# A change to a kernel

A Trainium2 kernel in raw Bass. Each change is traced through the code before it is run; then its result is given, and at the end why.

## The inputs

From the reference program:

~~~python
kernel_name = 'mk_xattn_ffn_d2_seqx_r8_cf6c20'
~~~

The reference program's inputs, by name, type and shape:

~~~text
x: float32 [2, 512, 128]
ctx_1024: float32 [2, 77, 128]
L0_xattn_Wqkv: float32 [384, 128]
L0_xattn_Wout: float32 [128, 128]
L0_xattn_b_out: float32 [128]
L0_xattn_Wgate: float32 [128, 128]
L0_xattn_b_gate: float32 [128]
L0_xattn_gamma: float32 [128]
L0_xattn_beta: float32 [128]
L0_ffn_Wg: float32 [128, 8]
L0_ffn_bg: float32 [8]
L0_ffn_W1: float32 [8, 128, 512]
L0_ffn_b1: float32 [8, 512]
L0_ffn_W2: float32 [8, 512, 128]
L0_ffn_b2: float32 [8, 128]
L1_xattn_W_Q: float32 [128, 128]
L1_xattn_b_Q: float32 [128]
L1_xattn_W_K: float32 [128, 128]
L1_xattn_b_K: float32 [128]
L1_xattn_W_V: float32 [128, 128]
L1_xattn_b_V: float32 [128]
L1_xattn_W_O: float32 [128, 128]
L1_xattn_b_O: float32 [128]
L1_ffn_router_w: float32 [8, 128]
L1_ffn_w1: float32 [8, 128, 512]
L1_ffn_w2: float32 [8, 512, 128]
~~~

## The kernel

This version passes the check below. Parts that the changes do not touch are left out, as marked.

~~~python
import numpy as np
import concourse.bass as bass
from concourse import mybir
from contextlib import ExitStack
B, T, D = 2, 512, 128
KV = 77
H, DH = 16, 8
P = 128
TILES = B * T // P
TB = T // P
KP = KV + 1
Q4 = 4
BN = 128
NEAR = P * BN // T + 2
LOW = 64
ST = 3 * H // Q4 * DH
GT = 2
GROUPS = TILES // GT
GQ = GT * P
UG = H // Q4
UNITS = UG * GROUPS
AHEAD = 2
RING = 4
E, K2 = 8, 2
FF = 512
FC = FF // P
SLOT = 384
SC = SLOT // P
PIECE = 2
PIECES = E // PIECE
RAWS = 3
NSLOT = E * SLOT
NPAIR = B * T * K2
ROW = D + 1
CAP_D = int(1.25 * B * T * K2 / E) + 1
EPS = 1e-5
SCALE = DH ** -0.5
GATE_DIV = float(np.float32(1.0) / np.float32(1.0 + 1e-6))
WARM_START = 13
WARM_SUM = 12
WARM_TAIL = [0, 2]
WARM_ROWS = [3, 3]
C_COS, C_SIN, C_MASK = 0, T, 2 * T
C_IOTA = C_MASK + Q4
C_PAIR = C_IOTA + E
C_BROW = C_PAIR + TILES * K2
C_BCOL = C_BROW + TB * KP
C_END = C_BCOL + TB * P
R_BOUT, R_BGATE, R_BO, R_BV, R_BG, R_B2 = 0, D, 2 * D, 3 * D, 4 * D, 4 * D + E
R_END = R_B2 + E * D
V_GAMMA, V_BETA, V_BOUT, V_BQ, V_BK, V_B1 = 0, 1, 2, 3, 4, 5
V_END = V_B1 + E * FC
W_FIRST = 5
W_NAMES = ["q0", "q0p", "k0", "k0p", "v0", "out0", "gate0", "q1", "k1", "v1", "o1"]
PE_STEPS = [dict(gate3=5, project=4, gate=7, turn=9, logits=10, ranks=11, next_context=8, next_parts=10,
                 next_keys=11, turn3=7, logits3=9, ranks3=10),
            dict(project=4, turn=7, logits=7, ranks=9)]
DVE_STEPS = [dict(attended=5, projected3=6, residual3=7, hidden3=9, projected=8, residual=9, hidden=10,
                  choose=12, slots=13, next_context=11, next_parts=13, next_keys=14, choose3=11, slots3=12),
             dict(attended=5, residual=7, hidden=8, choose=10, slots=11)]
ACT_STEPS = [dict(projected3=4, tanh3=5, projected=5, tanh=7, copies=8, turned=9),
             dict(copies=9, turned=7)]
POOL_STEPS = [dict(deviation=10, residual=12, send=15),
              dict(deviation=5, residual=7, send=10)]
PE_QUERIES = [[(-1, "tokens", 0), (-1, "queries", 0), (-1, "keys", 0), (-1, "tokens", 1), (-1, "tokens", 2),
# ... lines 66 to 70 left out
ACT_QUERIES = [[(-1, "tokens", 0), (-1, "keys", 0), (-1, "tokens", 1), (-1, "high", 0), (-1, "tokens", 2),
# ... lines 72 to 76 left out
DVE_QUERIES = [[(-1, "rotated", 0), (-1, "keys", 0), (-1, "rotated", 1), (-1, "stack", 0), (-1, "rotated", 2),
# ... lines 78 to 83 left out
WEIGHT_TURNS = [[6, 7, 8, 9], [3, 4, 5, 6]]
def at_turn(queries, turn):
    return [(name, g) for when, name, g in queries if when == turn]
def due(steps, u):
    for name, delay in steps.items():
        g, rest = divmod(u - delay - (UG - 1), UG)
        if name[-1] == "3":
            if u == UNITS - 1 + delay:
                yield name[:-1], GROUPS - 1
        elif rest == 0 and 0 <= g < GROUPS and not (g == GROUPS - 1 and name + "3" in steps):
            yield name, g
# ... lines 95 to 98 left out
    def weights(out):
        inv = BN / out
        at = (np.arange(out) + 0.5) * inv - 0.5
        w = np.maximum(0.0, 1.0 - np.abs(at[None, :] - np.arange(BN)[:, None]) / max(inv, 1.0))
        return w / w.sum(axis=0, keepdims=True)
# ... lines 104 to 128 left out
def two_block_kernel(nc, x, ctx, consts, sq, cols, rows, wg, wr, w1b, w2b, w1d, w2d, out):
    F32, BF16, U32 = mybir.dt.float32, mybir.dt.bfloat16, mybir.dt.uint32
    F32R = mybir.dt.float32r
    ALU = mybir.AluOpType
    ACT = mybir.ActivationFunctionType
    AX = mybir.AxisListType
    with ExitStack() as stack:
        def sb(name, shape, dt=F32):
            return stack.enter_context(nc.sbuf_tensor(name, shape, dt))
        def sem(name):
            return stack.enter_context(nc.semaphore(name))
        sent = [nc.dram_tensor(f"sent{m}", (NSLOT, ROW), F32, kind="Internal").ap() for m in range(2)]
        back = [nc.dram_tensor(f"back{m}", (NPAIR, D), F32, kind="Internal").ap() for m in range(2)]
        cst = sb("cst", [P, C_END])
        sqw = sb("sqw", [P, len(W_NAMES), D])
        col = sb("col", [P, V_END])
        row = sb("row", [P, R_END])
        router = sb("router", [P, 2, E])
        w1hi = sb("w1hi", [P, E, FF], F32R)
        w1lo = sb("w1lo", [P, E, FF], F32R)
        w2 = sb("w2", [P, E, FC, D])
        blank = sb("blank", [P, SC, ROW])
        identr = sb("identr", [P, P], F32R)
        ident = identr[:].bitcast(F32)
# ... lines 153 to 156 left out
        hidb = sb("hidb", [P, TILES, D])
        pairu = sb("pairu", [P, E, SC], U32)
        xres = sb("xres", [P, TILES, D])
        hid = sb("hid", [P, TILES, D])
# ... lines 161 to 210 left out
        wtok = sb("wtok", [P, TILES, K2])
        xe = sb("xe", [P, E, SC, ROW])
        xhi = sb("xhi", [P, 2, SLOT], F32R)
        xlo = sb("xlo", [P, 2, SLOT], F32R)
        hT = sb("hT", [P, 2, FC, SLOT])
        ye = probT[:].rearrange("p g h q -> p (g h q)")[:, 0:E * SC * D].rearrange("p (e c d) -> p e c d", e=E, c=SC)
        got = xe[:].rearrange("p e c d -> p (e c d)")[:, 0:TILES * K2 * D]\
            .rearrange("p (t k d) -> p t k d", t=TILES, k=K2)
        raw = hT[:].rearrange("p a f s -> p (a f s)").rearrange("p (n e f) -> p n e f", e=PIECE, f=FF)
        most = sb("most", [P, 1])
        mostu = sb("mostu", [P, 1], U32)
        wover = sb("wover", [P, TILES, E])
        overh = hT[:].rearrange("p a f s -> p (a f s)")[:, 0:FC * T].rearrange("p (f t) -> p f t", f=FC)
        ps = stack.enter_context(nc.psum_tensor("ps", [P, 8, 512], F32))
        BS, BK, BND, BMX, BY, BR = 0, 2, 4, 5, 6, 7
        STACK_BANKS = [BS, BK, BY, BY]
        def tokens_bank(g):
            return (BR, BND)[g % 2]
        def queries_bank(g):
            return (BY, BMX, BY, BND)[g]
        def weight(name):
            return sqw[:, W_NAMES.index(name), :]
# ... lines 233 to 306 left out
        s_silu = [sem(f"expert_silu{m}") for m in range(2)]
        s_down = [sem(f"expert_down{m}") for m in range(2)]
        s_ye = [sem(f"expert_out{m}") for m in range(2)]
        s_back = [sem(f"rows_back{m}") for m in range(2)]
        s_got = [sem(f"rows_gathered{t}") for t in range(TILES)]
# ... lines 312 to 319 left out
        CAP = [SLOT, CAP_D]
        EVEN = [c + c % 2 for c in CAP]
        def place(u):
            g, j = divmod(u, UG)
            return g // (GROUPS // B), GQ * g, j
        def stacked(g, i):
            return (qst[0:ST, 2 * i:2 * i + 2, GQ * g:GQ * g + GQ],
                    ps[0:ST, STACK_BANKS[g] + i, :].rearrange("p (j t) -> p j t", j=2))
        def chunk_rows(cap, c):
            return min(P, cap - P * c)
        def overflows(eng):
            eng.wait_ge(s_most, 1)
            return eng.If(eng.value_load(mostu[0:1, 0:1], min_val=0, max_val=B * T) > SLOT)
        block = stack.enter_context(nc.Block())
        @block.sync
        def _(sp):
            xt = x.rearrange("b (t p) d -> p (b t) d", p=P)
            sp.dma_start(ctxs[:], ctx.rearrange("b k d -> k b d")).then_inc(s_ctx, 16)
            for b in range(B):
                sp.dma_start(xres[:, TB * b:TB * b + TB, :], xt[:, TB * b:TB * b + TB, :]).then_inc(s_x[b], 16)
            square = sq.rearrange("p (n d) -> p n d", d=D)
            sp.dma_start(sqw[:, 0:W_FIRST, :], square[:, 0:W_FIRST, :]).then_inc(s_sq, 16)
            sp.dma_start(sqw[:, W_FIRST:, :], square[:, W_FIRST:, :]).then_inc(s_rows, 16)
            sp.dma_start(row[:], rows.broadcast_to([P, R_END])).then_inc(s_rows, 16)
            sp.dma_start(router[:, 0, :], wg).then_inc(s_rows, 16)
            sp.dma_start(router[:, 1, :], wr).then_inc(s_rows, 16)
            def blanks(m):
                for e in range(E):
                    sp.dma_start(sent[m][e * SLOT:(e + 1) * SLOT, :].rearrange("(c p) d -> p c d", p=P),
                                 blank[:]).then_inc(s_blank[m], 16)
                for n in range(TILES):
                    sp.dma_start(back[m][n * GQ:(n + 1) * GQ, :].rearrange("(c p) d -> p c d", p=P),
                                 blank[:, 0:K2, 0:D]).then_inc(s_blank[m], 16)
            def first_weights(m, k):
                if k >= RAWS:
                    sp.wait_ge(s_w1lo[m], k - RAWS + 1)
                w = (w1b, w1d)[m].rearrange("p (n e f) -> p n e f", e=PIECE, f=FF)
                sp.dma_start(raw[:, k % RAWS], w[:, k]).then_inc(s_w1[k], 16)
            sp.wait_ge(s_set, 2)
            blanks(0)
            for k in range(RAWS):
                first_weights(0, k)
            sp.dma_start(w2[:], w2b.rearrange("p (e c d) -> p e c d", e=E, c=FC)).then_inc(s_w2[0], 16)
            blanks(1)
            for k in range(RAWS, PIECES):
                first_weights(0, k)
            for m in range(2):
                sp.wait_ge(s_sent[m], 16 * NPAIR // P)
                for e in range(E):
                    if m == 1:
                        sp.wait_ge(s_pair[0], e + 1)
                        sp.wait_ge(s_xT[0], e + 1)
                    sp.dma_start(xe[:, e, :, :], sent[m][e * SLOT:(e + 1) * SLOT, :]
                                 .rearrange("(c p) d -> p c d", p=P)).then_inc(s_xe[e], 16)
                sp.wait_ge(s_back[m], 16 * E * SC)
                for g in range(GROUPS):
                    if m == 1:
                        sp.wait_ge(s_sum[0], GT * (g + 1))
                    sp.dma_start(got[:, GT * g:GT * g + GT, :, :],
                                 back[m][g * GQ * K2:(g + 1) * GQ * K2, :].rearrange("(t p k) d -> p t k d", p=P, k=K2))\
                      .then_inc(s_got[g], 16)
                if m == 0:
                    sp.wait_ge(s_down[0], E)
                    sp.wait_ge(s_sum[0], 1)
                    for k in range(RAWS):
                        first_weights(1, k)
                    sp.dma_start(w2[:], w2d.rearrange("p (e c d) -> p e c d", e=E, c=FC)).then_inc(s_w2[1], 16)
                    for k in range(RAWS, PIECES):
                        first_weights(1, k)
            ot = out.rearrange("b (t p) d -> p (b t) d", p=P)
            for g in range(GROUPS):
                sp.wait_ge(s_sum[1], GT * (g + 1))
                sp.dma_start(ot[:, GT * g:GT * g + GT, :], xres[:, GT * g:GT * g + GT, :]).then_inc(s_out, 16)
            sp.wait_ge(s_out, 16 * GROUPS)
        @block.gpsimd
        def _(pool):
            pool.memset(power[:], -0.5).then_inc(s_iset, 1)
            square = attT[:, 0, 0:P]
            pool.memset(square, 0.0).then_inc(s_iset, 1)
            pool.memset(tri[:], 1.0).then_inc(s_iset, 1)
            pool.memset(ones[:], 1.0).then_inc(s_iset, 1)
            pool.memset(onepad[:], 0.0).then_inc(s_iset, 1)
            pool.memset(vpad[:], 0.0).then_inc(s_iset, 1)
            pool.memset(one[:], 1.0).then_inc(s_iset, 1)
            pool.memset(sel[:].bitcast(F32), 0.0).then_inc(s_iset, 1)
            pool.memset(blank[:, :, 0:D], 0.0).then_inc(s_set, 1)
            pool.memset(blank[:, :, D:ROW], float(NPAIR)).then_inc(s_set, 1)
            pool.wait_ge(s_iset, 8)
            pool.affine_select(out=square, in_=square, compare_op=ALU.not_equal, fill=1.0, base=0,
                               pattern=[[-1, P]], channel_multiplier=1).then_inc(s_iset, 1)
            pool.wait_ge(s_iset, 9)
            pool.tensor_copy(identr[:], square).then_inc(s_set, 1)
            step = [0]
            def link(ins):
                step[0] += 1
                ins.then_inc(s_pool, 1)
                pool.wait_ge(s_pool, step[0])
            count = [0]
            def deviations(var, parts=P):
                count[0] += 1
                pool.wait_ge(s_var, count[0])
                link(pool.tensor_scalar_add(vare[0:parts, var], mv[0:parts, var, 1], EPS))
                pool.tensor_tensor(rstd[0:parts, var], vare[0:parts, var], power[0:parts, var],
                                   ALU.pow).then_inc(s_rstd, 1)
            def of_batch(b):
                return slice(TB * b, TB * b + TB)
            def of_group(g):
                return slice(GT * g, GT * g + GT)
            def send(m, g):
                pool.wait_ge(s_slot[m], g + 1)
                pool.wait_ge(s_hidk[m], g + 1)
                if g == 0:
                    pool.wait_ge(s_blank[m], 16 * (E + TILES))
                for t in range(GT * g, GT * g + GT):
                    for k in range(K2):
                        pool.indirect_dma_start(
                            sent[m], bass.IndirectOffsetOnAxis(ap=slotu[:, t, k:k + 1], axis=0),
                            hidk[:, t, k, :], None, bounds_check=NSLOT - 1, oob_is_err=False).then_inc(s_sent[m], 16)
            def residual(g):
                pool.wait_ge(s_hid[1], g + 1)
                pool.tensor_tensor(base[:, of_group(g), :], xres[:, of_group(g), :], hidk[:, of_group(g), 0, 0:D],
                                   ALU.add).then_inc(s_base, 1)
            def low_weights(m, k):
                pool.wait_ge(s_w1hi[m], k + 1)
                w = slice(PIECE * k, PIECE * k + PIECE)
                pool.tensor_tensor(w1lo[:, w, :], raw[:, k % RAWS], w1hi[:, w, :].bitcast(F32), ALU.subtract)\
                    .then_inc(s_w1lo[m], 1)
            def route(m):
                for u in range(UNITS + max(POOL_STEPS[m].values())):
                    if u in WEIGHT_TURNS[m]:
                        low_weights(m, WEIGHT_TURNS[m].index(u))
                    for name, g in due(POOL_STEPS[m], u):
                        if name == "deviation":
                            deviations(of_group(g))
                        elif name == "residual":
                            if m == 1:
                                residual(g)
                        else:
                            send(m, g)
            def give_back(m):
                for e in range(E):
                    pool.wait_ge(s_xe[e], 16 * (m + 1))
                    if m == 1:
                        pool.wait_ge(s_back[0], 16 * E * SC)
                    pool.tensor_copy(pairu[:, e, :], xe[:, e, :, D]).then_inc(s_pair[m], 1)
                for e in range(E):
                    pool.wait_ge(s_pair[m], e + 1)
                    pool.wait_ge(s_ye[m], e + 1)
                    for c in range(SC):
                        n = chunk_rows(CAP[m], c)
                        pool.indirect_dma_start(
                            back[m], bass.IndirectOffsetOnAxis(ap=pairu[0:n, e, c:c + 1], axis=0),
                            ye[0:n, e, c, :], None, bounds_check=NPAIR - 1, oob_is_err=False).then_inc(s_back[m], 16)
            def rotary_sum(g):
                pool.wait_ge(s_rope, g + 1)
                q = q32[:, g % 2, :]
                pool.tensor_tensor(q, q, ropeb[:, g % 2, :], ALU.add).then_inc(s_qsum, 1)
            def low_queries(g):
                pool.wait_ge(s_qhi, g + 1)
                if g >= 2:
                    pool.wait_ge(s_qrep, g - 1)
                pool.tensor_tensor(qlo[:, g % 2, :], q32[:, g % 2, :], qhi[:, g % 2, :].bitcast(F32), ALU.subtract)\
                    .then_inc(s_qlo, 1)
            deviations(slice(0, B), KV)
            for b in range(B):
                deviations(of_batch(b))
            pool.affine_select(out=tri[:], in_=tri[:], compare_op=ALU.is_gt, fill=0.0, base=0,
                               pattern=[[1, P]], channel_multiplier=-1).then_inc(s_set, 1)
            for j in range(4):
                pool.memset(onepad[:, j, DH * j:DH * j + DH], 1.0).then_inc(s_set, 1)
            pool.wait_ge(s_set, 3)
            blocks = ident.rearrange("p (j c) -> p j c", j=UG)
            n = ST // 3
            pool.tensor_copy(sel[:, 0, :, 0:n], blocks).then_inc(s_set, 1)
            pool.tensor_copy(sel[:, 1, :, n:2 * n], blocks).then_inc(s_set, 1)
            pool.tensor_copy(sel[:, 0, :, 2 * n:3 * n], blocks).then_inc(s_set, 1)
            for b in range(B):
                deviations(of_batch(b))
            for g in range(GROUPS):
                rotary_sum(g)
                low_queries(g)
            pool.wait_ge(s_rows, 64)
            pool.wait_ge(s_cst, 32)
            for b in range(B):
                s = of_batch(b)
                pool.tensor_tensor(base[:, s, :], xres[:, s, :], hid[:, s, :], ALU.add).then_inc(s_hbase, 1)
                pool.tensor_tensor(hidb[:, s, :], hid[:, s, :],
                                   row[:, R_BOUT:R_BOUT + D].unsqueeze(1).broadcast_to([P, TB, D]),
                                   ALU.subtract).then_inc(s_hbase, 1)
            pool.tensor_copy(hidk[:, :, :, D], cst[:, C_PAIR:C_PAIR + TILES * K2].rearrange("p (t k) -> p t k", k=K2))\
                .then_inc(s_pool, 1)
            step[0] += 1
            pool.wait_ge(s_pool, step[0])
# ... lines 513 to 519 left out
        def _(act):
# ... lines 521 to 528 left out
            def high_weights(m, k):
                act.wait_ge(s_w1[k], 16 * (m + 1))
                act.copy(w1hi[:, PIECE * k:PIECE * k + PIECE, :], raw[:, k % RAWS]).then_inc(s_w1hi[m], 1)
            def load_table(func, n):
                act.activation(spare[0:1, n:n + 1], one[0:1, 0:1], func)
            def maxima(a, u):
                b, at, j = place(u)
                act.wait_ge(s_pkT[a], u + 1)
                act.copy(qst[ST:ST + Q4, j, at:at + GQ], ps[0:Q4, BMX, GQ * (u % 2):GQ * (u % 2) + GQ])\
                   .then_inc(s_pkTsb[a], 1)
            def attention(a, u):
                if u == 0:
                    maxima(a, 0)
                g, rest = divmod(u - AHEAD - 1, UG)
                if rest == UG - 1 and 0 <= g < GROUPS:
                    act.wait_ge(s_pv[a], UG * (g + 1))
                    if g >= 1:
                        act.wait_ge(s_att[a], g)
                    act.copy(numden, ps[:, BND, :].rearrange("p (i t) -> p i t", i=2)).then_inc(s_nd[a], 1)
                if u < UNITS:
                    act.wait_ge(s_st[a], u + 1)
                    if u >= RING:
                        act.wait_ge(s_pv[a], u - RING + 1)
                    act.activation(probT[0:KV, u % RING].rearrange("p (i q) t -> p i (q t)", i=2),
                                   ps[0:KV, BK:BK + 2, :], ACT.Exp).then_inc(s_exp[a], 1)
                if u + 1 < UNITS:
                    maxima(a, u + 1)
            def tanh(a, g):
                act.wait_ge(s_z, g + 1)
                act.activation(norm[:, GT * g:GT * g + GT, :], ps[:, BY, 0:GQ].rearrange("p (t d) -> p t d", t=GT),
                               ACT.Tanh, scale=0.5).then_inc(s_tanh, 1)
            def projected(a, g):
                act.wait_ge(s_yz, g + 1)
                act.activation(yT, ps[:, BY, 0:GQ], ACT.Identity, bias=col[:, V_BOUT:V_BOUT + 1]).then_inc(s_yT, 1)
            def copies(m, g):
                act.wait_ge(s_hid[m], g + 1)
                s = slice(GT * g, GT * g + GT)
                act.copy(hidk[:, s, 1, 0:D], hidk[:, s, 0, 0:D]).then_inc(s_hidk[m], 1)
            def turned(m, g):
                act.wait_ge(s_hTp[m], g + 1)
                b, at = divmod(g, GROUPS // B)
                act.copy(inT[:, b, GQ * at:GQ * at + GQ], ps[:, BR, 0:GQ]).then_inc(s_hTsb[m], 1)
            def weights(m):
                act.wait_ge(s_dif[m], GROUPS)
                act.activation(wexp[:], wdif[:], ACT.Exp).then_inc(s_wexp[m], 1)
            steps = dict(projected=projected, tanh=tanh, copies=copies, turned=turned)
            def experts(m):
                act.wait_ge(s_w1lo[m], PIECES)
                for e in range(E):
                    for f in range(FC):
                        n = FC * e + f
                        act.wait_ge(s_up[m], n + 1)
                        if e >= 2:
                            act.wait_ge(s_down[m], e - 1)
                        bias = col[:, V_B1 + n:V_B1 + n + 1] if m == 0 else 0.0
                        act.activation(hT[:, e % 2, f, 0:CAP[m]], ps[:, 2 + n % 4, 0:CAP[m]], ACT.Silu,
                                       bias=bias).then_inc(s_silu[m], 1)
            def keys_out(a):
                act.wait_ge(s_krep, a + 1)
                rep = ps[0:ST, BND:BND + 2, :].rearrange("p i (j c) -> p (i j) c", j=2)
                act.copy(krep[:], rep[:, :, 0:B * KP]).then_inc(s_krepsb, 1)
            def attention_input(a, g):
                act.wait_ge(s_inTp, GROUPS * a + g + 1)
                b, at = divmod(g, GROUPS // B)
                dst = inT[:, b, GQ * at:GQ * at + GQ]
                if a == 0:
                    act.activation(dst, ps[:, tokens_bank(g), 0:GQ], ACT.Identity, scale=col[:, V_GAMMA:V_GAMMA + 1],
                                   bias=col[:, V_BETA:V_BETA + 1]).then_inc(s_inT, 1)
                else:
                    act.copy(dst, ps[:, tokens_bank(g), 0:GQ]).then_inc(s_inT, 1)
            def high_queries(a, g):
                if g >= 2:
                    act.wait_ge(s_qrep, GROUPS * a + g - 1)
                if a == 0:
                    act.wait_ge(s_qsum, g + 1)
                    act.copy(qhi[:, g % 2, :], q32[:, g % 2, :]).then_inc(s_qhi, 1)
                else:
                    act.wait_ge(s_q, GROUPS + g + 1)
                    act.activation(qhi[:, g % 2, :], ps[:, queries_bank(g), 0:GQ], ACT.Identity,
                                   bias=col[:, V_BQ:V_BQ + 1]).then_inc(s_qhi, 1)
            def stack_half(a, g):
                act.wait_ge(s_qrep, GROUPS * a + g + 1)
                act.copy(*stacked(g, 0)).then_inc(s_qstA, 1)
            def query_steps(a, turn):
                for name, g in at_turn(ACT_QUERIES[a], turn):
                    if name == "tokens":
                        attention_input(a, g)
                    elif name == "high":
                        high_queries(a, g)
                    elif name == "stack":
                        stack_half(a, g)
                    elif a == 0:
                        keys_out(0)
            for a in range(2):
                query_steps(a, -1)
                load_table(ACT.Exp, 2 + a)
# ... lines 625 to 649 left out
        def _(dve):
            order = {s_dve: 0, s_oorder: 0}
            def link(ins, on=s_dve):
                order[on] += 1
                ins.then_inc(on, 1)
                dve.wait_ge(on, order[on])
            def variances(src, n, at, parts=P):
                for k in range(n):
                    last = dve.bn_stats(stats[0:parts, at + k, :], src[:, k, :])
                link(last)
                for k in range(n):
                    last = dve.bn_aggr(mv[0:parts, at + k, :], stats[0:parts, at + k, :])
                last.then_inc(s_var, 1)
            group = [0]
            def normed(dst, src, n, at, parts=P):
                group[0] += 1
                dve.wait_ge(s_rstd, group[0])
                for k in range(n):
                    last = dve.tensor_scalar(dst[:, k, :], src[:, k, :], mv[0:parts, at + k, 0:1],
                                             rstd[0:parts, at + k:at + k + 1], ALU.subtract, ALU.mult)
                return last
            def attention(a, u):
                if u < UNITS:
                    dve.wait_ge(s_sc[a], u + 1)
                    s = ps[:, BS:BS + 2, 0:Q4 * KP].rearrange("p i (q k) -> p i q k", q=Q4)[:, :, :, 0:KV]
                    dve.tensor_reduce(peak[:, u % 2], s, AX.X, ALU.max, negate=True).then_inc(s_peak[a], 1)
            def rows_of(g):
                return slice(GT * g, GT * g + GT)
            def attended(a, g):
                dve.wait_ge(s_nd[a], g + 1)
                b, at = divmod(g, GROUPS // B)
                link(dve.reciprocal(rden, numden[:, 1]))
                dve.tensor_tensor(attT[:, b, GQ * at:GQ * at + GQ], numden[:, 0], rden, ALU.mult)\
                   .then_inc(s_att[a], 1)
            def projected(a, g):
                dve.wait_ge(s_yz, g + 1)
                dve.wait_ge(s_yT, g + 1)
                if g == 0:
                    dve.wait_ge(s_hbase, 2 * B)
                dve.tensor_tensor(ytok[:, rows_of(g), :], ps[:, BY, GQ:2 * GQ].rearrange("p (t d) -> p t d", t=GT),
                                  hidb[:, rows_of(g), :], ALU.subtract).then_inc(s_yread, 1)
            def residual(a, g):
# ... lines 692 to 699 left out
                else:
                    dve.wait_ge(s_yz, GROUPS + g + 1)
                    bo = row[:, R_BO:R_BO + D].unsqueeze(1).broadcast_to([P, GT, D])
                    dve.tensor_tensor(ytok[:, s, :], ps[:, BY, 0:GQ].rearrange("p (t d) -> p t d", t=GT), bo, ALU.add)\
                       .then_inc(s_yread, 1)
# ... lines 705 to 707 left out
            def hidden(m, g):
                if m == 1 and g == 0:
                    dve.wait_ge(s_sent[0], 16 * NPAIR // P)
                normed(hidk[:, rows_of(g), 0, 0:D], xres[:, rows_of(g), :], GT, GT * g).then_inc(s_hid[m], 1)
# ... lines 712 to 735 left out
            def slots(m, g):
# ... lines 737 to 740 left out
                link(dve.tensor_reduce(rank[:, s, :], ranked[:, s], AX.X, ALU.add))
                dve.tensor_scalar(over[:, s, :], rank[:, s, :], float(CAP[m]), float(NSLOT), ALU.is_ge, ALU.mult)
                link(dve.scalar_tensor_tensor(out=slot[:, s, :], in0=topf[:, s, :], scalar=float(SLOT),
                                              in1=rank[:, s, :], op0=ALU.mult, op1=ALU.add))
# ... lines 745 to 748 left out
            def keys_and_values(a):
# ... lines 750 to 766 left out
                for b in range(B):
                    v = ps[0:KV, 3, b * D:(b + 1) * D].rearrange("p (g j d) -> p g j d", g=4, j=4)
                    for j in range(4):
# ... lines 770 to 772 left out
                        else:
                            bv = row[0:KV, R_BV:R_BV + D].rearrange("p (g j d) -> p g j d", g=4, j=4)
                            last = dve.tensor_tensor(dst, v[:, :, j, :], bv[:, :, j, :], ALU.add)
                last.then_inc(s_kvfree, 1)
            def stack_keys(a, b):
                dve.wait_ge(s_krepsb, a + 1)
                own = cst[0:ST, C_MASK:C_MASK + Q4].unsqueeze(1).unsqueeze(3).broadcast_to([ST, UG, Q4, KP])
                dve.tensor_tensor(kst[0:ST, b].rearrange("p (j q) k -> p j q k", j=UG),
                                  krep[:, :, b * KP:(b + 1) * KP].unsqueeze(2).broadcast_to([ST, UG, Q4, KP]), own,
                                  ALU.mult).then_inc(s_kvsb, 1)
            def next_context(m, g):
                if g == GROUPS - 1:
                    dve.wait_ge(s_ctxT, 2)
                    dve.tensor_copy(kinT[:], ps[:, BS, 0:B * KV].rearrange("p (b k) -> p b k", b=B)).then_inc(s_kin, 1)
            def next_parts(m, g):
                if g == GROUPS - 1:
                    keys_and_values(1)
            def next_keys(m, g):
                if g == GROUPS - 1:
                    for b in range(B):
                        stack_keys(1, b)
            steps = dict(attended=attended, projected=projected, residual=residual, hidden=hidden,
                         choose=choose, slots=slots, next_context=next_context, next_parts=next_parts,
                         next_keys=next_keys)
            def queries(g):
                at = GQ * (g % (GROUPS // B))
                dve.wait_ge(s_q, g + 1)
                if g >= 2:
                    dve.wait_ge(s_qlo, g - 1)
                dve.tensor_tensor(q32[:, g % 2, :], ps[:, queries_bank(g), 0:GQ], cst[:, C_COS + at:C_COS + at + GQ], ALU.mult)
                dve.tensor_tensor(ropeb[:, g % 2, :], ps[:, queries_bank(g), GQ:2 * GQ], cst[:, C_SIN + at:C_SIN + at + GQ],
                                  ALU.mult).then_inc(s_rope, 1)
            def low_queries(g):
                dve.wait_ge(s_qhi, GROUPS + g + 1)
                if g >= 2:
                    dve.wait_ge(s_qrep, GROUPS + g - 1)
                dve.scalar_tensor_tensor(out=qlo[:, g % 2, :], in0=ps[:, queries_bank(g), 0:GQ], scalar=col[:, V_BQ:V_BQ + 1],
                                         in1=qhi[:, g % 2, :].bitcast(F32), op0=ALU.add, op1=ALU.subtract)\
                   .then_inc(s_qlo, 1)
            def stack_half(a, g):
                dve.wait_ge(s_qrep, GROUPS * a + g + 1)
                dve.tensor_copy(*stacked(g, 1)).then_inc(s_qstD, 1)
            def experts(m):
                def rows(e):
                    dve.wait_ge(s_xT[m], e + 1)
                    if e >= 2:
                        dve.wait_ge(s_up[m], FC * (e - 1))
                    x = ps[:, e % 2, 0:EVEN[m]]
                    dve.tensor_copy(xhi[:, e % 2, 0:EVEN[m]], x).then_inc(s_xhi[m], 1)
                    dve.wait_ge(s_xhi[m], e + 1)
                    dve.tensor_tensor(xlo[:, e % 2, 0:EVEN[m]], x, xhi[:, e % 2, 0:EVEN[m]].bitcast(F32), ALU.subtract)\
                       .then_inc(s_xTsb[m], 1)
                def outputs(e):
                    dve.wait_ge(s_down[m], e + 1)
                    if m == 1 and e == 0:
                        dve.wait_ge(s_back[0], 16 * E * SC)
                    for c in range(SC):
                        n = chunk_rows(CAP[m], c)
                        src = ps[0:n, 6 + e % 2, c * P:(c + 1) * P]
                        if m == 0:
                            last = dve.tensor_tensor(ye[0:n, e, c, :], src, row[0:n, R_B2 + e * D:R_B2 + (e + 1) * D],
                                                     ALU.add)
                        else:
                            last = dve.tensor_copy(ye[0:n, e, c, :], src)
                    last.then_inc(s_ye[m], 1)
                def weights():
                    dve.wait_ge(s_wexp[m], 1)
                    link(dve.tensor_scalar(wden[:], wexp[:], 1.0, None, ALU.add))
                    link(dve.reciprocal(wtok[:, :, 0], wden[:]))
                    link(dve.tensor_tensor(wtok[:, :, 1], wexp[:], wtok[:, :, 0], ALU.mult))
                weights()
                rows(0)
                for e in range(E + 1):
                    if e + 1 < E:
                        rows(e + 1)
                    if e >= 1:
                        outputs(e - 1)
            def combine(m, g):
                src = xres if m == 0 else base
                dve.wait_ge(s_got[g], 16 * (m + 1))
                if m == 1:
                    dve.wait_ge(s_base, g + 1)
                tiles = range(GT * g, GT * g + GT)
                for t in tiles:
                    last = dve.scalar_tensor_tensor(out=norm[:, t, :], in0=got[:, t, 0, :], scalar=wtok[:, t, 0:1],
                                                    in1=src[:, t, :], op0=ALU.mult, op1=ALU.add)
                link(last)
                for t in tiles:
                    dve.scalar_tensor_tensor(out=xres[:, t, :], in0=got[:, t, 1, :], scalar=wtok[:, t, 1:2],
                                             in1=norm[:, t, :], op0=ALU.mult, op1=ALU.add).then_inc(s_sum[m], 1)
            def before_attention(g):
                combine(0, g)
                dve.wait_ge(s_sum[0], GT * (g + 1))
                variances(xres[:, rows_of(g), :], GT, GT * g)
            def attention_norm(g):
                normed(norm[:, rows_of(g), :], xres[:, rows_of(g), :], GT, GT * g).then_inc(s_norm, 1)
            def bias_parts():
                dve.wait_ge(s_cstb, 16)
                by_key = cst[:, C_BROW:C_BROW + TB * KP].rearrange("p (t k) -> p t k", t=TB)
                dve.tensor_copy(btok[:], cst[:, C_BCOL:C_BCOL + TB * P].rearrange("p (t k) -> p t k", t=TB)).then_inc(s_bfac, 1)
                dve.tensor_copy(bkey[:], by_key).then_inc(s_bhigh, 1)
                dve.wait_ge(s_bhigh, 1)
                dve.tensor_tensor(bkey[LOW:P], by_key[LOW:P], bkey[LOW:P].bitcast(F32), ALU.subtract).then_inc(s_bfac, 1)
            dve.wait_ge(s_ctx, 16)
            variances(ctxs[:], B, 0, KV)
            normed(ctxn[:], ctxs[:], B, 0, KV).then_inc(s_ctxn, 1)
            dve.wait_ge(s_ctxn, 1)
# ... lines 880 to 914 left out
            dve.wait_ge(s_rows, 64)
            link(dve.tensor_scalar(gbias[:], row[:, R_BG:R_BG + E], GATE_DIV, None, ALU.mult))
            for u in range(UNITS + max(DVE_STEPS[0].values())):
                attention(0, u)
# ... lines 919 to 922 left out
            with overflows(dve):
# ... lines 924 to 929 left out
                for e in range(E):
                    b2 = row[:, R_B2 + e * D:R_B2 + (e + 1) * D].unsqueeze(1).broadcast_to([P, TB, D])
                    for b in range(B):
                        dve.wait_ge(s_odown, B * e + b + 1)
# ... lines 934 to 952 left out
        def _(pe):
            def warm_up(n, bank=BR):
                for _ in range(n):
                    pe.matmul(ps[:, bank, 0:GQ], ident, blank[:, 0:2, 0:D], start=True, stop=True)
            def transposed(bank, src, n, parts=P):
                for k in range(n):
                    last = pe.matmul(ps[:, bank, k * parts:(k + 1) * parts], src(k), ident[0:parts, 0:parts],
                                     start=True, stop=True, is_transpose=True)
                return last
# ... lines 962 to 975 left out
            def maxima(a, u):
                pe.wait_ge(s_peak[a], u + 1)
                for i in range(GT):
                    at = GQ * (u % 2) + i * P
                    last = pe.matmul(ps[0:Q4, BMX, at:at + P], peak[:, u % 2, i, :], identr[:], start=True, stop=True)
                last.then_inc(s_pkT[a], 1)
# ... lines 982 to 1030 left out
            def gate(a, g):
                pe.wait_ge(s_yT, g + 1)
                pe.wait_ge(s_yread, g + 1)
                for k in range(GT):
                    z = ps[:, BY, k * D:(k + 1) * D]
                    pe.matmul(z, one[:], row[0:1, R_BGATE:R_BGATE + D], start=True, stop=False)
                    last = pe.matmul(z, yT[:, k * P:(k + 1) * P], weight("gate0"), start=False, stop=True)
                last.then_inc(s_z, 1)
            def turn(m, g):
                pe.wait_ge(s_hid[m], g + 1)
                if g >= 1:
                    pe.wait_ge(s_slot[m], g)
                if m == 1 and g == 0:
                    pe.wait_ge(s_inT, 2 * GROUPS)
                transposed(BR, lambda k: hidk[:, GT * g + k, 0, 0:D], GT).then_inc(s_hTp[m], 1)
            def logits(m, g):
                pe.wait_ge(s_hTsb[m], g + 1)
                b, at = divmod(g, GROUPS // B)
                for k in range(GT):
                    q0 = GQ * at + k * P
                    last = pe.matmul(ps[:, BR, k * E:(k + 1) * E], inT[:, b, q0:q0 + P], router[:, m, :],
                                     start=True, stop=True)
                last.then_inc(s_log[m], 1)
            def ranks(m, g):
                pe.wait_ge(s_pick[m], g + 1)
                for k in range(GT):
                    t = GT * g + k
                    for s in range(t + 1):
                        last = pe.matmul(ps[:, BR, P + k * E:P + (k + 1) * E], tri[:] if s == t else ones[:],
                                         picked[:, s, :], start=(s == 0), stop=(s == t))
                if m == 0 and g == GROUPS - 1:
                    for t in range(TILES):
                        last = pe.matmul(ps[:, BR, 2 * P:2 * P + E], ones[:], picked[:, t, :],
                                         start=(t == 0), stop=(t == TILES - 1))
                last.then_inc(s_rank[m], 1)
            def project_kv(a):
                pe.wait_ge(s_kin, a + 1)
                names = (("k0", 0), ("k0p", 256)) if a == 0 else (("k1", 0),)
                for name, at in names:
                    pe.matmul(ps[:, 2, at:at + B * KV], weight(name), kinT[:].rearrange("p b k -> p (b k)"),
                              start=True, stop=True)
                for b in range(B):
                    last = pe.matmul(ps[0:KV, 3, b * D:(b + 1) * D], kinT[:, b, :], weight(f"v{a}"),
                                     start=True, stop=True)
                last.then_inc(s_kv, 1)
            def stack_k(a):
                pe.wait_ge(s_ksplit, a + 1)
                n = ST // 3
                for j in range(UG):
                    for i, part in enumerate((khi, khi, klo)):
                        last = pe.matmul(ps[n * i:n * i + n, BND + j // 2, 256 * (j % 2):256 * (j % 2) + B * KP],
                                         ident[:, n * j:n * j + n], part[:].bitcast(F32).rearrange("p b k -> p (b k)"),
                                         start=True, stop=True)
                last.then_inc(s_krep, 1)
            def next_context(m, g):
                if g == GROUPS - 1:
                    pe.wait_ge(s_peak[0], UNITS)
                    transposed(BS, lambda k: ctxs[:, k, :], B, KV).then_inc(s_ctxT, 1)
            def next_parts(m, g):
                if g == GROUPS - 1:
                    pe.wait_ge(s_exp[0], UNITS)
                    project_kv(1)
            def next_keys(m, g):
                if g == GROUPS - 1:
                    pe.wait_ge(s_nd[0], GROUPS)
                    stack_k(1)
            steps = dict(project=project, gate=gate, turn=turn, logits=logits, ranks=ranks, next_context=next_context,
                         next_parts=next_parts, next_keys=next_keys)
            def stack_q(a, g):
                pe.wait_ge(s_qlo, GROUPS * a + g + 1)
                if a == 0 and g == 1:
                    pe.wait_ge(s_kvfree, 1)
                if g == 3:
                    pe.wait_ge(s_qstA, GROUPS * a + 3)
                    pe.wait_ge(s_qstD, GROUPS * a + 3)
                for j in range(UG):
                    for i, part in enumerate((qhi, qlo)):
                        last = pe.matmul(ps[0:ST, STACK_BANKS[g] + j // 2, GQ * (j % 2):GQ * (j % 2) + GQ], sel[:, i, j, :],
                                         part[:, g % 2, :], start=(i == 0), stop=(i == 1))
                last.then_inc(s_qrep, 1)
            def tokens_in(a, g):
                pe.wait_ge(s_norm, g // (GROUPS // B) + 1 if a == 0 else B + g + 1)
                if g >= 2:
                    pe.wait_ge(s_inT, GROUPS * a + g - 1)
                elif g == 1:
                    pe.wait_ge(s_krepsb, a + 1)
                transposed(tokens_bank(g), lambda k: norm[:, GT * g + k, :], GT).then_inc(s_inTp, 1)
            def project_q(a, g):
                b, at = divmod(g, GROUPS // B)
                q = inT[:, b, GQ * at:GQ * at + GQ]
                pe.wait_ge(s_inT, GROUPS * a + g + 1)
                if g >= 2:
                    pe.wait_ge(s_rope if a == 0 else s_qlo, g - 1 if a == 0 else GROUPS + g - 1)
                last = pe.matmul(ps[:, queries_bank(g), 0:GQ], weight(f"q{a}"), q, start=True, stop=True)
                if a == 0:
                    last = pe.matmul(ps[:, queries_bank(g), GQ:2 * GQ], weight("q0p"), q, start=True, stop=True)
                last.then_inc(s_q, 1)
            def query_steps(a, turn):
                for name, g in at_turn(PE_QUERIES[a], turn):
                    if name == "tokens":
                        tokens_in(a, g)
                    elif name == "queries":
                        project_q(a, g)
                    elif name == "keys":
                        stack_k(0)
                    else:
                        stack_q(a, g)
            def attention(a):
                query_steps(a, -1)
                scores(a, 0)
                query_steps(a, 0)
                maxima(a, 0)
                scores(a, 1)
                query_steps(a, 1)
                for u in range(UNITS + max(PE_STEPS[a].values())):
                    if u < UNITS:
                        shifted_scores(a, u)
                    query_steps(a, u + 2)
                    if u + 1 < UNITS:
                        maxima(a, u + 1)
                    if u + 2 < UNITS:
                        scores(a, u + 2)
                    if AHEAD <= u < UNITS + AHEAD:
                        attend(a, u - AHEAD)
                    if u >= UNITS + AHEAD:
                        warm_up(WARM_TAIL[a], 1)
                    for name, g in due(PE_STEPS[a], u):
                        steps[name](a, g)
            def experts(m):
                cap = CAP[m]
                pe.wait_ge(s_w2[m], 16)
                pe.wait_ge(s_w1lo[m], PIECES)
                pe.wait_ge(s_slot[m], GROUPS)
                if m == 0:
                    pe.wait_ge(s_most, 1)
                    pe.wait_ge(s_kvfree, 2)
                def rows_in(e):
                    pe.wait_ge(s_xe[e], 16 * (m + 1))
                    if e >= 2:
                        pe.wait_ge(s_xTsb[m], e - 1)
                    for c in range(SC):
                        n = chunk_rows(EVEN[m], c)
                        last = pe.matmul(ps[:, e % 2, c * P:c * P + n], xe[0:n, e, c, 0:D], ident[0:n, 0:n],
                                         start=True, stop=True, is_transpose=True)
                    last.then_inc(s_xT[m], 1)
                def up(e):
                    pe.wait_ge(s_xTsb[m], e + 1)
                    for f in range(FC):
                        n = FC * e + f
                        if n >= 4:
                            pe.wait_ge(s_silu[m], n - 3)
                        parts = ((w1hi, xhi), (w1hi, xlo), (w1lo, xhi))
                        for i, (w, x) in enumerate(parts):
                            last = pe.matmul(ps[:, 2 + n % 4, 0:EVEN[m]], w[:, e, f * P:(f + 1) * P],
                                             x[:, e % 2, 0:EVEN[m]], start=(i == 0), stop=(i == len(parts) - 1))
                        last.then_inc(s_up[m], 1)
                def down(e):
                    pe.wait_ge(s_silu[m], FC * (e + 1))
                    if e >= 2:
                        pe.wait_ge(s_ye[m], e - 1)
                    for c in range(SC):
                        n = chunk_rows(cap, c)
                        for f in range(FC):
                            last = pe.matmul(ps[0:n, 6 + e % 2, c * P:(c + 1) * P], hT[:, e % 2, f, c * P:c * P + n],
                                             w2[:, e, f, :], start=(f == 0), stop=(f == FC - 1))
                    last.then_inc(s_down[m], 1)
                pe.wait_ge(s_sent[m], 16 * NPAIR // P)
                warm_up(WARM_ROWS[m], 2)
                rows_in(0)
                for e in range(E + 1):
                    if e + 1 < E:
                        rows_in(e + 1)
                    if e < E:
                        up(e)
                    if e >= 1:
                        down(e - 1)
            pe.wait_ge(s_set, 3)
            pe.wait_ge(s_ctxn, 1)
            transposed(0, lambda k: ctxn[:, k, :], B, KV).then_inc(s_ctxT, 1)
            warm_up(WARM_START)
            pe.wait_ge(s_sq, 16)
            project_kv(0)
            pe.wait_ge(s_set, 11)
            pe.wait_ge(s_kones, B)
            pe.wait_ge(s_iset, 8)
            pe.wait_ge(s_rows, 64)
            attention(0)
            experts(0)
            pe.wait_ge(s_ye[0], E)
            with overflows(pe):
                for e in range(E):
                    for b in range(B):
                        n = B * e + b
                        for f in range(FC):
                            if n >= 1:
                                pe.wait_ge(s_osilu, FC * (n - 1) + f + 1)
                            for i, w in enumerate((w1hi, w1lo)):
                                last = pe.matmul(ps[:, f, :], w[:, e, f * P:(f + 1) * P].bitcast(F32), inT[:, b, :],
                                                 start=(i == 0), stop=(i == 1))
                            last.then_inc(s_oup, 1)
                        pe.wait_ge(s_osilu, FC * (n + 1))
                        if n >= 1:
                            pe.wait_ge(s_osum, n)
                        for k in range(TB):
                            for f in range(FC):
                                last = pe.matmul(ps[:, 4, k * P:(k + 1) * P], overh[:, f, k * P:(k + 1) * P],
                                                 w2[:, e, f, :], start=(f == 0), stop=(f == FC - 1))
                        last.then_inc(s_odown, 1)
            pe.wait_ge(s_got[0], 16)
            warm_up(WARM_SUM)
            attention(1)
            experts(1)
def partner(w):
    return w.reshape(D, H, 2, DH // 2)[:, :, ::-1, :].reshape(D, D)
def grouped(w):
    return w.reshape(-1, Q4, H // Q4, DH).transpose(0, 2, 1, 3).reshape(-1, D)
def kernel(x, ctx_1024, L0_xattn_Wqkv, L0_xattn_Wout, L0_xattn_b_out, L0_xattn_Wgate, L0_xattn_b_gate,
           L0_xattn_gamma, L0_xattn_beta, L0_ffn_Wg, L0_ffn_bg, L0_ffn_W1, L0_ffn_b1, L0_ffn_W2, L0_ffn_b2,
           L1_xattn_W_Q, L1_xattn_b_Q, L1_xattn_W_K, L1_xattn_b_K, L1_xattn_W_V, L1_xattn_b_V,
           L1_xattn_W_O, L1_xattn_b_O, L1_ffn_router_w, L1_ffn_w1, L1_ffn_w2):
    import concourse.bacc as bacc
    from concourse.bass_utils import run_bass_kernel_spmd
    a = {k: np.asarray(v) for k, v in locals().items() if k not in ("bacc", "run_bass_kernel_spmd")}
    wqkv = a["L0_xattn_Wqkv"]
    wq, wk, wv = wqkv[:D].T, wqkv[D:2 * D].T, wqkv[2 * D:].T
    square = [grouped(wq), grouped(partner(wq)), grouped(wk), grouped(partner(wk)), wv, a["L0_xattn_Wout"].T, a["L0_xattn_Wgate"].T,
              grouped(a["L1_xattn_W_Q"]), grouped(a["L1_xattn_W_K"]), a["L1_xattn_W_V"], a["L1_xattn_W_O"]]
    b1 = a["L0_ffn_b1"].reshape(E * FC, P).T
    cols = [a["L0_xattn_gamma"][:, None], a["L0_xattn_beta"][:, None], a["L0_xattn_b_out"][:, None],
            grouped(a["L1_xattn_b_Q"][None, :]).T, grouped(a["L1_xattn_b_K"][None, :]).T, b1]
    rows = [a["L0_xattn_b_out"], a["L0_xattn_b_gate"], a["L1_xattn_b_O"], a["L1_xattn_b_V"], a["L0_ffn_bg"],
            a["L0_ffn_b2"].reshape(-1)]
    def up(w):
        return w.transpose(1, 0, 2).reshape(P, E * FF)
    def down(w):
        return w.reshape(E, FC, P, D).transpose(2, 0, 1, 3).reshape(P, E * FC * D)
# ... lines 1267 to 1275 left out
    args = [nc.dram_tensor(k, v.shape, mybir.dt.from_np(v.dtype), kind="ExternalInput").ap() for k, v in arrays.items()]
    out = nc.dram_tensor("out", (B, T, D), mybir.dt.float32, kind="ExternalOutput").ap()
# ... lines 1278 to 1281 left out
~~~

## The check

Each version is built for the chip and then run in the instruction-level simulator with its race detector on. The run must end, and the outputs must be finite and agree with the reference within bounds. A version can fail by a data race, a semaphore race, a deadlock, NaN or inf, wrong values, a read of memory that it has not written, or a refusal by the build. The simulator fills memory that was never written with NaN and refuses most reads of bytes that still belong to an earlier tile. The race detector takes semaphore waits and drains, with what follows from them, as order. Queue order serves between TensorE's matmuls and transposes, except in the row-tile case below; on another engine it does not order a compute instruction's write after an earlier compute instruction's read, whatever the distance. It also counts as data races, when nothing orders them, two engines on one PSUM bank and 32-partition quadrant, reads included; two matmuls from different row tiles of one tiling mode into one bank and quadrant; and two Pool instructions in which different Q7 cores both read or both write the same 16 partitions, the cores being counted from each operand's start partition. A wait on an engine's compute instruction covers its earlier compute instructions. Most reads of SBUF or PSUM bytes last written under another tensor's name are refused, padding included.

## Change 1, to the kernel above

~~~diff
--- before.py
+++ after.py
@@ -379,7 +379,7 @@
                                  back[m][g * GQ * K2:(g + 1) * GQ * K2, :].rearrange("(t p k) d -> p t k d", p=P, k=K2))\
                       .then_inc(s_got[g], 16)
                 if m == 0:
-                    sp.wait_ge(s_down[0], E)
+                    sp.wait_ge(s_down[0], SC * E)
                     sp.wait_ge(s_sum[0], 1)
                     for k in range(RAWS):
                         first_weights(1, k)
@@ -464,9 +464,9 @@
                     pool.tensor_copy(pairu[:, e, :], xe[:, e, :, D]).then_inc(s_pair[m], 1)
                 for e in range(E):
                     pool.wait_ge(s_pair[m], e + 1)
-                    pool.wait_ge(s_ye[m], e + 1)
                     for c in range(SC):
                         n = chunk_rows(CAP[m], c)
+                        pool.wait_ge(s_ye[m], SC * e + c + 1)
                         pool.indirect_dma_start(
                             back[m], bass.IndirectOffsetOnAxis(ap=pairu[0:n, e, c:c + 1], axis=0),
                             ye[0:n, e, c, :], None, bounds_check=NPAIR - 1, oob_is_err=False).then_inc(s_back[m], 16)
@@ -579,7 +579,7 @@
                         n = FC * e + f
                         act.wait_ge(s_up[m], n + 1)
                         if e >= 2:
-                            act.wait_ge(s_down[m], e - 1)
+                            act.wait_ge(s_down[m], SC * (e - 1))
                         bias = col[:, V_B1 + n:V_B1 + n + 1] if m == 0 else 0.0
                         act.activation(hT[:, e % 2, f, 0:CAP[m]], ps[:, 2 + n % 4, 0:CAP[m]], ACT.Silu,
                                        bias=bias).then_inc(s_silu[m], 1)
@@ -823,18 +823,18 @@
                     dve.tensor_tensor(xlo[:, e % 2, 0:EVEN[m]], x, xhi[:, e % 2, 0:EVEN[m]].bitcast(F32), ALU.subtract)\
                        .then_inc(s_xTsb[m], 1)
                 def outputs(e):
-                    dve.wait_ge(s_down[m], e + 1)
                     if m == 1 and e == 0:
                         dve.wait_ge(s_back[0], 16 * E * SC)
                     for c in range(SC):
                         n = chunk_rows(CAP[m], c)
                         src = ps[0:n, 6 + e % 2, c * P:(c + 1) * P]
+                        dve.wait_ge(s_down[m], SC * e + c + 1)
                         if m == 0:
-                            last = dve.tensor_tensor(ye[0:n, e, c, :], src, row[0:n, R_B2 + e * D:R_B2 + (e + 1) * D],
+                            done = dve.tensor_tensor(ye[0:n, e, c, :], src, row[0:n, R_B2 + e * D:R_B2 + (e + 1) * D],
                                                      ALU.add)
                         else:
-                            last = dve.tensor_copy(ye[0:n, e, c, :], src)
-                    last.then_inc(s_ye[m], 1)
+                            done = dve.tensor_copy(ye[0:n, e, c, :], src)
+                        done.then_inc(s_ye[m], 1)
                 def weights():
                     dve.wait_ge(s_wexp[m], 1)
                     link(dve.tensor_scalar(wden[:], wexp[:], 1.0, None, ALU.add))
@@ -1187,13 +1187,13 @@
                 def down(e):
                     pe.wait_ge(s_silu[m], FC * (e + 1))
                     if e >= 2:
-                        pe.wait_ge(s_ye[m], e - 1)
+                        pe.wait_ge(s_ye[m], SC * (e - 1))
                     for c in range(SC):
                         n = chunk_rows(cap, c)
                         for f in range(FC):
                             last = pe.matmul(ps[0:n, 6 + e % 2, c * P:(c + 1) * P], hT[:, e % 2, f, c * P:c * P + n],
                                              w2[:, e, f, :], start=(f == 0), stop=(f == FC - 1))
-                    last.then_inc(s_down[m], 1)
+                        last.then_inc(s_down[m], 1)
                 pe.wait_ge(s_sent[m], 16 * NPAIR // P)
                 warm_up(WARM_ROWS[m], 2)
                 rows_in(0)
@@ -1216,7 +1216,7 @@
             pe.wait_ge(s_rows, 64)
             attention(0)
             experts(0)
-            pe.wait_ge(s_ye[0], E)
+            pe.wait_ge(s_ye[0], SC * E)
             with overflows(pe):
                 for e in range(E):
                     for b in range(B):
~~~

### Trace

1. The hunks, in the diff's order.
- SP: the gate before `first_weights(1, k)` goes from `s_down[0]` at `E` to `SC * E`. It guards `raw` (an alias of `hT`) and `w2`.
- Pool `give_back`: one `s_ye[m]` wait at `e + 1` becomes one per chunk, at `SC * e + c + 1`, before each scatter from `ye[0:n, e, c, :]`.
- ACT `experts`: the wait before `hT[:, e % 2, f]` is rewritten goes from `e - 1` to `SC * (e - 1)` on `s_down[m]`.
- DVE `outputs`: one `s_down[m]` wait at `e + 1` becomes one per chunk, and `s_ye[m]` is incremented per chunk. It reads PSUM banks 6 and 7 and writes `ye`.
- PE `down`: the `s_ye[m]` wait becomes `SC * (e - 1)`, and `s_down[m]` is incremented inside the `c` loop. It writes banks 6 and 7.
- PE main: `s_ye[0]` is awaited at `SC * E`.

2. Constants: SLOT = 384, P = 128, so SC = 3. E = 8, FC = 4. CAP is 384 for m = 0, and CAP_D = int(320) + 1 = 321 for m = 1. `chunk_rows` gives 128, 128, 128 for m = 0 and 128, 128, 65 for m = 1. All chunks are non-empty, so each expert raises both semaphores by 3, ending at 24 = `SC * E`.

3. SP gate: does 24 still mean the last `down` is complete? The 24th increment sits on the last matmul of e = 7, c = 2, and the Trainium skill's TensorE page states that matmuls start and complete in program order. All reads of `hT` and `w2` by `down` are therefore over, and `s_sum[0]` is still awaited beside it. Same meaning as before.

4. ACT gate: at e = 2 it waits for 3, which is the last chunk of e = 0, the previous user of `hT[:, 0]`. At e = 5 it waits for 12, the last chunk of e = 3. At e = 7 it waits for 18, the last chunk of e = 5. `hT[:, e % 2]` is reused only after all three chunks have read it; the relation is closed by `act.wait_ge(s_down[m], SC * (e - 1))`.

5. Pool: for e = 0, c = 0 the wait is 1, for e = 3, c = 1 it is 11, for e = 7, c = 2 it is 24. DVE raises `s_ye[m]` in the order (e, c), one for each write of `ye[0:n, e, c, :]`, so the k-th increment is exactly the k-th block. The scatter reads rows 0:n of that block with the same n. Its index `pairu` is covered by `s_pair[m]` at `e + 1`. The data read by each scatter is ready.

6. Can `ye`, which aliases `probT`, now be written too early? For e = 0, c = 0, DVE waits for `s_down[m]` at 1, which stands on a PE matmul issued after all of `attention(m)`; a wait on an engine's compute instruction covers its earlier compute instructions, so PE's reads of `probT` are over. ACT's exponentials were awaited before those PE reads, though `attend` is left out. For m = 1, `dve.wait_ge(s_back[0], 16 * E * SC)` still comes before the first write, so the old scatters have finished reading `ye`. Nothing is lost here.

7. Deadlock? PE runs `up(e)` and then `down(e - 1)`. In `down(2)` it needs `s_ye` at 3, from `outputs(0)`, which needs `s_down` 1, 2 and 3 from `down(0)`. DVE issues `rows(2)` before `outputs(0)`. `rows(2)` needs `s_xT` at 3, and PE's `rows_in(2)` comes before `up(1)` and `down(0)`. It also needs `s_up` at 4, from `up(0)`. For e = 7, `down(7)` waits for `s_ye` at 18, from `outputs(5)`. No cycle results, and each semaphore has one incrementing engine in order, so no count is ambiguous.

8. PE main: `s_ye[0]` at 24 is reached after `outputs(7)`, c = 2. It keeps its earlier meaning. Whether left-out lines also wait on these semaphores cannot be seen.

9. Now the PSUM side of `outputs` against `down`. Where are the three chunks? The destination is `ps[0:n, 6 + e % 2, c * P:(c + 1) * P]`: for e = 0 these are columns 0:128, 128:256 and 256:384, all of bank 6, on partitions 0:128. The bytes are disjoint but the bank and the four quadrants are shared.
- PE, e = 0, c = 0: four matmuls, and the last raises `s_down[0]` to 1.
- PE goes straight on to c = 1. There is no wait inside the `c` loop; the only waits in `down` are `s_silu` at its head and, for e >= 2, `s_ye` at `SC * (e - 1)`. Four matmuls write bank 6, columns 128:256.
- DVE, e = 0, c = 0: `dve.wait_ge(s_down[m], SC * e + c + 1)` is met at 1. The `tensor_tensor` then reads `src`, bank 6, columns 0:128.
Does anything order the DVE read with PE's c = 1 writes? The DVE wait covers only increments up to 1, hence only the c = 0 matmuls. PE's next wait on `s_ye[0]` is in `down(2)`, long after. So the read and the writes are unordered.

10. Could disjoint columns excuse it? The Trainium skill's PSUM page says a TensorE write with a VectorE read on one bank and 32-partition quadrant raises a collision even at disjoint columns, and that guarding must go by bank and quadrant. The check counts the same pair as a data race. The former wait at `e + 1` on an increment after c = 2 is what kept DVE off bank 6 until PE had left it; it went with this change.

11. A middle case, m = 0, e = 3: bank 7. At `s_down` = 10 DVE reads chunk 0 while PE writes chunks 1 and 2. At 11 it reads chunk 1 while PE writes chunk 2. At 12 it is safe. In m = 1 the last chunk writes 65 partitions, quadrants 0 to 2, which still meet DVE's 128-partition read. The exposure recurs in each expert.

12. Values: chunk 1's `start=True` clears only written-bits in bank 6, and chunk 0's group is complete, so the data of chunk 0 stays. The operand shapes are unchanged, so the build has nothing new to refuse.

13. Weighing: the counts, buffer reuse and progress hold. The one fault is the DVE read of bank `6 + e % 2` beside PE's next chunk in the same bank, unordered on every schedule and first met in `experts(0)` at e = 0. The forecast is a data race reported as a PSUM bank conflict.

Verdict before the run: it fails with a data race (chance of passing: 3 in 100).

### Result

The version failed with a data race.

~~~text
PsumBankConflict: PSUM bank conflict (core 0): DVE READ(ps) and the earlier PE WRITE(ps) both use PSUM bank 6, partitions 0-31, and nothing orders them: the earlier instruction is PE instruction #616 and engine DVE is only synchronized with PE instructions through #608.
Prior Instruction I-3117 :  PE Matmult out=[dt.float32@ps_set+3328:[[4096, 128], [1, 128]]] in=[dt.float32@w2_set+384:[[4096, 128], [1, 128]], dt.float32@hT_set+1408:[[3072, 128], [1, 128]]] start_tensor_calc=False stop_tensor_calc=True tile_size=(128, 128) tile_position=(0, 0)  update:S[expert_down0]++1
Current Instruction I-1703 : DVE TensorTensor wait:S[expert_down0]>=1 out=[dt.float32@probT_set:[[4096, 128], [1, 128]]] in=[dt.float32@ps_set+3072:[[4096, 128], [1, 128]], dt.float32@row_set+520:[[1544, 128], [1, 128]]] op=AluOpType.add  update:S[expert_out0]++1
~~~

## Trying a fix

Step 9 found it. `ps_set+3328` is bank 6, chunk 2, PE #616; DVE I-1703 reads `ps_set+3072`, chunk 0, and `expert_down0` at 1 covers PE only through #608. DVE must wait for the expert's last chunk; bank 6 holds all three, so `s_ye` alone can stay finer.

~~~diff
--- before.py
+++ after.py
@@ -829,5 +829,5 @@
                         n = chunk_rows(CAP[m], c)
                         src = ps[0:n, 6 + e % 2, c * P:(c + 1) * P]
-                        dve.wait_ge(s_down[m], SC * e + c + 1)
+                        dve.wait_ge(s_down[m], SC * (e + 1))
                         if m == 0:
                             done = dve.tensor_tensor(ye[0:n, e, c, :], src, row[0:n, R_B2 + e * D:R_B2 + (e + 1) * D],
~~~

At `SC * (e + 1)` all writes of `down(e)` are over before DVE reads the bank, and `down(e + 2)` still waits for `s_ye` at `SC * (e + 1)`. `down(e)` never needs `outputs(e)`, so no cycle appears, and both totals stay 24. Pool keeps its per-chunk scatters. The remaining risk is a wait on either semaphore in left-out lines, or an objection to the finer `s_ye` counts; both look small. Chance of passing: 93 in 100.

The patched version passed the check.

The run confirms that waiting for the whole expert clears the conflict, in simulation (the patched version was not run on a chip). It cures the fault, but gives up the DVE half of the change: no read starts before `down(e)` ends. The finer `s_down[m]` counts remain, with every printed wait on a multiple of SC, while Pool's scatters still follow single chunks. No run tested the Pool hunk alone.

## Why change 1 failed

The deciding rule is in the check's text and in the Trainium skill's PSUM page: order between two engines goes by bank and 32-partition quadrant, so disjoint columns do not help. In the kernel before the change, one increment after the last chunk, with `dve.wait_ge(s_down[m], e + 1)`, kept DVE away.

On a chip (not run) an overlap raises `PSUM_COLLISION`, and the reader mostly gets wrong data, by that page.

The trace in hindsight. The forecast was right. Step 9 decided it, and step 10 supplied the bank and quadrant rule. Step 9 followed chunk 1's writes; the message names chunk 2's last matmul, which step 11's pattern also covers.

Steps 2 to 5 hold on recounting: SC = 3, totals of 24, `CAP_D` = 321, ACT waits of 3, 12 and 18, and Pool waits of 1, 11 and 24.

Step 6 rested partly on the left-out `attend`, and step 8 on unseen waits. The failing run stopped at the conflict, so it does not settle them. The patched version's pass speaks in simulation for the per-chunk counts and for progress, though with DVE waiting for whole experts rather than for the single chunks that step 7 traced.

To carry over. When a semaphore between TensorE and a PSUM reader is split from once per group to once per chunk, check that the next chunk's matmuls go to another bank or to other 32-partition quadrants, or wait for the reader, or let the reader wait for the group's last chunk: disjoint columns of one bank and quadrant can still collide.
